# A change to a kernel

A Trainium2 kernel in raw Bass. Each change is traced through the code before it is run; then its result is given, and at the end why.

## The inputs

The reference program's inputs, by name, type and shape:

~~~text
x: float32 [16, 128, 128]
ctx_1024: float32 [16, 128, 128]
g_xattn: float32 [4]
g_ffn: float32 [4]
L0_xattn_W_proj: float32 [128, 128]
L0_xattn_b_proj: float32 [128]
L0_ffn_Wg: float32 [128, 8]
L0_ffn_W1: float32 [8, 128, 256]
L0_ffn_W2: float32 [8, 128, 256]
L0_ffn_W3: float32 [8, 256, 128]
L1_xattn_gamma_x: float32 [128]
L1_xattn_beta_x: float32 [128]
L1_xattn_gamma_l: float32 [128]
L1_xattn_beta_l: float32 [128]
L1_xattn_Wq: float32 [128, 512]
L1_xattn_Wkv: float32 [128, 1024]
L1_xattn_Wo: float32 [512, 128]
L1_ffn_router_w: float32 [16, 128]
L1_ffn_router_bias: float32 [16]
L1_ffn_up_proj: float32 [16, 128, 64]
L1_ffn_gate_proj: float32 [16, 128, 64]
L1_ffn_down_proj: float32 [16, 64, 128]
L1_ffn_sh_gate: float32 [128, 128]
L1_ffn_sh_up: float32 [128, 128]
L1_ffn_sh_down: float32 [128, 128]
L2_xattn_W_q: float32 [128, 128]
L2_xattn_b_q: float32 [128]
L2_xattn_W_k: float32 [128, 128]
L2_xattn_b_k: float32 [128]
L2_xattn_W_v: float32 [128, 128]
L2_xattn_b_v: float32 [128]
L2_xattn_W_out: float32 [128, 128]
L2_xattn_b_out: float32 [128]
L2_ffn_W_r: float32 [128, 128]
L2_ffn_W_k: float32 [128, 128]
L2_ffn_W_v: float32 [128, 128]
L2_ffn_mu_r: float32 [128]
L2_ffn_mu_k: float32 [128]
L3_xattn_Wq: float32 [128, 128]
L3_xattn_bq: float32 [128]
L3_xattn_Wk: float32 [128, 128]
L3_xattn_bk: float32 [128]
L3_xattn_Wv: float32 [128, 128]
L3_xattn_bv: float32 [128]
L3_xattn_Wo: float32 [128, 128]
L3_xattn_bo: float32 [128]
L3_ffn_Wr: float32 [8, 128]
L3_ffn_W1: float32 [8, 512, 128]
L3_ffn_b1: float32 [8, 512]
L3_ffn_W2: float32 [8, 128, 512]
L3_ffn_b2: float32 [8, 128]
~~~

## The kernel

This version passes the check below. Parts that the changes do not touch are left out, as marked.

~~~python
import concourse.bass as bass
from concourse import mybir
from contextlib import ExitStack
import numpy as np
FP32 = mybir.dt.float32
BF16 = mybir.dt.bfloat16
FP32R = mybir.dt.float32r
U32 = mybir.dt.uint32
I32 = mybir.dt.int32
ALU = mybir.AluOpType
ACT = mybir.ActivationFunctionType
AX = mybir.AxisListType
B, T, D = 16, 128, 128
EPS = 1e-5
NH, DH = 16, 8
HG = 4
NG = NH // HG
L1H, L1D = 8, 64
L1P = L1H // 2
INNER = L1H * L1D
WINDOW = 64
MASKED = -1e30
E0, H0 = 8, 256
E1, H1 = 16, 64
E3, M3 = 8, 512
TOP_SHIFTS = 5
SHARE = B * T
REGIONS = (E0 + 1, E1 + 1)
LINE = D + 4
RING = 8
LINES = 6
TAGS = 8192
PARTS = (0, 2, 6, 11, B)
# ... lines 34 to 36 left out
CONSTS = [("ident", 128), ("cos", T), ("sin", T), ("headmask", HG), ("earlier", T), ("mirror", T),
          ("column", 2 * B - 1), ("mean", B), ("window", T), ("countdown0", E0), ("countdown1", E1), ("owner", B)]
# ... lines 39 to 45 left out
def width(parts):
    return sum(n for _, n in parts)
def views(tile, parts):
    at, out = 0, {}
# ... lines 50 to 53 left out
def split(ap, b):
    return ap.rearrange("p (a b) -> p a b", b=b)
def over(ap, n, axis):
    p, a = ap.shape
    return ap.unsqueeze(axis).broadcast_to([p, n, a] if axis == 1 else [p, a, n])
# ... lines 59 to 62 left out
def wait(eng, sem, value):
    if not isinstance(value, int) or value > 0:
        eng.wait_ge(sem, value)
# ... lines 66 to 75 left out
class Semaphores:
    pass
# ... lines 78 to 83 left out
        self.nc, self.core, self.held, self.following, self.cleared = nc, core, [], [], False
    def new(self, prefix, text, following=False):
        made = [self.nc.alloc_semaphore(f"{prefix}_{name}") for name in text.split()]
        if following:
            self.following += made
        else:
            self.held += made
        return made
# ... lines 92 to 96 left out
        self.core.used = self.following + ([] if self.cleared else self.held)
# ... lines 98 to 104 left out
class Core:
    pass
def set_up(nc, ctx, k, a):
    def sb(name, shape, dt=FP32):
        return ctx.enter_context(nc.sbuf_tensor(name, shape, dt))
    k.x = sb("x_tok", [T, B, D])
    k.ctx = sb("ctx_tok", [T, B, D])
    k.ctxT = sb("ctx_feat", [D, B, T])
    k.xT = sb("xhat_feat", [D, B, T])
    k.rows_t = sb("rows", [128, width(ROWS)])
    k.rows = views(k.rows_t, ROWS)
    k.cols_t = sb("cols", [128, width(COLS)])
    k.cols = views(k.cols_t, COLS)
    k.consts_t = sb("consts", [128, width(CONSTS)])
    k.c = views(k.consts_t, CONSTS)
    k.maskb = sb("mask_bias", [128, 128 + 4 * T], BF16)
# ... lines 121 to 133 left out
    k.experts1 = sb("experts_f1", [128, E1, 2 * H1 + D])
    k.line = sb("routed_lines", [T, LINES, 2, LINE])
# ... lines 136 to 141 left out
    k.ones = sb("ones_and_earlier", [T, 2, T], BF16)
    k.count = sb("expert_numbers", [T, E1])
    k.limits = sb("block_limits", [T, SHARE // T])
    k.upto = sb("up_to", [T, E1])
    k.numbers = sb("block_numbers", [T, 2, 2 * SHARE // T + E1 - 1])
    k.mine = sb("spare_lines", [T, RING])
    k.prod = sb("picked_slots", [T, 2, E1])
    k.late = sb("late_results", [T, 2, 2, LINE])
    k.tg = sb("tanh_gates", [128, 8])
    k.tgb = sb("gated_bias", [128, 3, D])
    k.omu = sb("one_minus_mu", [128, 2])
    k.half = sb("half_and_eps", [128, 2])
    k.logits = sb("logits", [128, B, E1])
# ... lines 155 to 158 left out
    k.to = sb("block_to", [T, RING], U32)
    k.small = sb("small", [128, 256])
    k.bank = ctx.enter_context(nc.psum_tensor("banks", [128, 8, 512], FP32))
def scratch(nc, ctx, k):
    k.e, k.pT, k.work, k.mid = (ctx.enter_context(nc.sbuf_tensor(name, shape, FP32)) for name, shape in (
# ... lines 164 to 171 left out
    t.gate = split(e[:, 1536:1536 + 2 * 512], 512)
    t.hidT = split(e[:, 2560:2560 + 3 * 512], 512)
    t.weights = split(w[:, 2048:2048 + COPIES * 512], 512)
    t.hid = split(w[:, 0:3 * T], T)
    t.y = split(w[:, 1024:2048], D)
    t.both = w[:, 2048:2048 + B * 2 * D].rearrange("p (b j d) -> p b j d", b=B, j=2)
# ... lines 178 to 198 left out
def routing_steps(nc, k, s, ld, n, layer):
# ... lines 200 to 226 left out
    def begin(pool):
        nc.gpsimd.iota(k.hist[:, 0, 0:n], [[SHARE // T, n]], base=0, channel_multiplier=0,
                       allow_small_or_imprecise_dtypes=True).then_inc(s.marked, 1)
        nc.gpsimd.memset(k.hist[:, 1, 0:n], 0.0).then_inc(s.marked, 1)
        if layer == 2:
            nc.gpsimd.iota(k.marks[:, :, :], [[2 * T, B], [1, 2]], base=TAGS, channel_multiplier=2,
                           allow_small_or_imprecise_dtypes=True).then_inc(s.marked, 1)
        pool.wait_ge(s.marked, 3 if layer == 2 else 2)
    def count(pool, b):
# ... lines 236 to 258 left out
def late_steps(nc, k, s, ld, layer):
# ... lines 260 to 267 left out
    def add_late(dve, b):
        wait(dve, ld.late[b % 2], 32 * (B // 2 * layer + b // 2 + 1))
        for j in range(2):
            wait(dve, s.half, b + 1) if j else None
            nc.vector.scalar_tensor_tensor(k.x[:, b, :], k.late[:, b % 2, j, 0:D], k.shares[:, j, b:b + 1], k.x[:, b, :],
                                           ALU.mult, ALU.add).then_inc(s.late if j else s.half, 1)
# ... lines 274 to 277 left out
def norm_scratch(tile, at_):
    st = split(tile[:, at_:at_ + 12], 6)
# ... lines 280 to 358 stand in the diff
     s.o, s.oTp, s.xh2, s.xT2, s.xh, s.xTp, s.vpad, s.pv, s.oT, s.out, s.logits, s.xhT,
     s.qkv, s.max, s.recip, s.biased, s.padded, s.kept) = sems.new(tag, """
        q keys shifted scores ots added logits_out xs2 otr exp pT ptr o oTp xh2 xT2 xh xTp vpad pv
        oT out logits xhT qkv max recip biased padded kept""")
    c, cols = k.c, k.cols
    bank = k.bank
    MA, MB, PT = 6, 7, 4
# ... lines 366 to 376 left out
    vtok = k.values2 if project else k.ctx
    mx = split(k.small[:, 0:2 * NH], NH)
    rc = k.small[:, 32:48]
    first = norm_scratch(k.small, 64)
    second = norm_scratch(k.small, 96)
    s1, s2 = norm_names(sems, tag + "_in"), norm_names(sems, tag + "_out")
    if w_gate is not None:
# ... lines 384 to 389 stand in the diff
        ahead_names(sems, tag, s)
        products, add_bias, copy_keys, done = context_steps(nc, k, s, ld, "wk3", "b3k", "wv3", "b3v", k.keys3, k.values3,
                                                            (0, 1, 2, 3, 4, 5, 7, 6))
    stats1, dev1, norm1 = layer_norm_steps(nc, k, s1, *first)
    stats2, dev2, norm2 = layer_norm_steps(nc, k, s2, *second)
    with nc.Block() as block:
        @block.sync
# ... lines 397 to 402 stand in the diff
                        for i in range(3):
                            sp.dma_start(k.experts0[:, :, 256 * i:256 * i + 256],
                                         split(a.weights[1][:, 2048 * i:2048 * i + 2048], 256)).then_inc(ld.weights[1], 16)
                        sp.dma_start(a.weight_tiles[2][:, :], a.weights[2]).then_inc(ld.weights[2], 16)
                    from_ = (part if part <= E0 else part - REGIONS[0]) * SHARE
                    lines = region[from_:from_ + SHARE, :].rearrange("(p q) d -> p (q d)", p=128)
                    for i in range(2):
                        sp.dma_start(lines[:, i * half:i * half + half],
                                     k.mid[:, 0:half]).then_inc(ld.empty[part > E0], 16)
# ... lines 412 to 415 left out
                for half in range(2):
                    sp.dma_start(k.experts1[0:H1, :, 2 * H1:].rearrange("h (e two) d -> h e two d", two=2)[:, :, half, :],
                                 a.down[half].rearrange("e h d -> h e d")).then_inc(ld.weights[3], 16)
                for n in (4, 5):
                    sp.dma_start(a.weight_tiles[n][:, :], a.weights[n]).then_inc(ld.weights[n], 16)
                then.sync(sp)
        @block.tensor
        def _(pe):
            def scores(first):
                def stage(b, sl):
# ... lines 426 to 431 stand in the diff
                                                kx[rows_, sl, :, :].rearrange("p j t -> p (j t)"),
                                                start=True, stop=not masked)
                    if masked:
                        for g in range(first, first + 2):
                            for near, far in ((0, WINDOW), (WINDOW, 0)):
                                rows_ = slice(near, near + WINDOW)
                                last = nc.tensor.matmul(split(bank[rows_, g, :], T)[:, :, far:far + WINDOW],
                                                        k.maskb[rows_, near:near + WINDOW],
                                                        split(k.maskb[rows_, 128:], T)[:, :, far:far + WINDOW],
# ... lines 441 to 443 left out
            def output_transpose(b, sl):
# ... lines 445 to 449 left out
                for g in range(NG):
                    last = nc.tensor.transpose(bank[:, MB, g * 128:(g + 1) * 128], ots[:, g * 128:(g + 1) * 128],
                                               c["ident"])
                last.then_inc(s.otr, 1)
            def probs(first):
                def stage(b, sl):
                    wait(pe, s.exp, b + 1)
                    for g in range(first, first + 2):
# ... lines 458 to 463 stand in the diff
                                                       k.e[:, sl, h * T:(h + 1) * T], c["ident"])
                        last.then_inc(s.ptr, 1)
                return stage
            def out_T(b, sl):
                wait(pe, s.o, b + 1)
                nc.tensor.transpose(bank[:, MB, 0:T], o, c["ident"]).then_inc(s.oTp, 1)
            def next_T(b, sl):
# ... lines 471 to 473 left out
                    wait(pe, s.logits_out, b)
                wait(pe, s.xs2, b)
# ... lines 476 to 481 stand in the diff
                wait(pe, s.q, b)
                if not project:
                    wait(pe, s.picked, b - 6)
                nc.tensor.transpose(bank[:, MA, 0:T], xh[:, sl, :], c["ident"]).then_inc(s.xTp, 1)
            def pv(b, sl):
                wait(pe, s.pT, b * NG + NG)
                wait(pe, s.vpad, b + 1)
                for g in range(NG):
                    for j in range(HG):
                        h = g * HG + j
                        last = nc.tensor.matmul(bank[32 * j:32 * j + 32, PT, g * T:(g + 1) * T], vpad[:, sl, h, :],
# ... lines 493 to 500 stand in the diff
                                 start=True, stop=True).then_inc(s.logits, 1)
# ... lines 502 to 525 stand in the diff
                    nc.vector.tensor_reduce(mx[:, sl, 8 * half:8 * half + 8],
                                            bank[:, 2 * half:2 * half + 2, :].rearrange("p g (j t) -> p (g j) t", j=HG),
                                            AX.X, ALU.max).then_inc(s.max, 1)
                return stage
            def shift(half):
                def stage(b, sl):
                    wait(dve, s.max, b * 2 + (half + 1))
                    wait(dve, s.ptr, b * NG - NG)
                    nc.vector.tensor_tensor(split(k.e[:, sl, 1024 * half:1024 * half + 1024], T),
# ... lines 535 to 544 left out
            def add(b, sl):
# ... lines 546 to 559 left out
                wait(dve, s.added, b + 1)
                stats2(dve, at(k.x, b), sl, b + 1, s.xh2)
            def norm_out(b, sl):
# ... lines 563 to 568 stand in the diff
            walk(dve, [(shift(1), 4), (norm_in, 1), (stats_in, 0), (maximum(0), 3), (add, 6), (shift(0), 3),
                  (maximum(1), 3), (divide, 5)]
                 if project else
                 [(shift(1), 5), (stats_in, 0), (chosen, 9), (norm_out, 8), (add, 7), (maximum(0), 4),
                  (stats_out, 7), (shift(0), 4), (placed, 9), (maximum(1), 4), (divide, 6), (norm_in, 1)])
            if not project:
                then.vector(dve)
        @block.gpsimd
        def _(pool):
            def dev_in(b, sl):
# ... lines 579 to 592 stand in the diff
                nc.gpsimd.tensor_copy(vpad[:, sl, :, 0:DH], split(at(vtok, b), DH)).then_inc(s.vpad, 1)
            def counted(b, sl):
                if b < B - 1:
                    count(pool, b)
            def sent(b, sl):
                if b == 0:
                    pool.wait_ge(ld.empty[0], 32 * (E0 + 1))
                send(pool, b)
# ... lines 601 to 611 stand in the diff
        def _(act):
            def exps(b, sl):
                wait(act, s.shifted, b * 2 + 2)
                nc.scalar.activation(k.e[:, sl, :], k.e[:, sl, :], ACT.Exp, scale=float(1 / np.sqrt(DH))).then_inc(s.exp, 1)
            def probs_out(b, sl):
# ... lines 617 to 621 left out
            def out_T(b, sl):
# ... lines 623 to 625 left out
            def next_T(b, sl):
# ... lines 627 to 629 left out
            def in_T(b, sl):
# ... lines 631 to 633 left out
            def queries(b, sl):
# ... lines 635 to 639 left out
                if project:
                    nc.scalar.activation(qT[:, sl, :], bank[:, MA, 128:256], ACT.Identity, bias=cols["b_q"]).then_inc(s.q, 1)
                else:
                    nc.scalar.activation(qT[:, sl, :], bank[:, MA, 0:T], ACT.Copy).then_inc(s.q, 1)
            def outputs(b, sl):
                wait(act, s.pv, b + 1)
                wait(act, s.otr, b)
                nc.scalar.activation(ots, bank[:, PT, :], ACT.Copy).then_inc(s.ots, 1)
            def logits(b, sl):
# ... lines 649 to 659 stand in the diff
    bank = k.bank
    def products(pe):
        pe.wait_ge(ld.weights[4], 16)
        for q in range(4):
            for b in range(4 * q, 4 * q + 4):
                last = nc.tensor.matmul(bank[:, banks[q], (b % 4) * T:(b % 4 + 1) * T], k.ctxT[:, b, :], k.w[value_weight],
                                        start=True, stop=True)
            last.then_inc(s.ahead_v, 1)
# ... lines 668 to 687 left out
def latent_attention(nc, sems, k, ld, following):
# ... lines 689 to 691 left out
     s.logits, s.inv, s.max, s.nmax, s.xh, s.kept, s.halved) = sems.new("a1", """
        ch lh v inT q k_ctx k_lat exp scores k1 kvT t1 k3 t2 q1 v1 norm pT oT ptr pv added logits_out
        out xh2 xs2 xT2 logits inv max nmax xh kept halved""")
    c, cols, bank, w = k.c, k.cols, k.bank, k.work
    MA, MB, PT = 6, 7, 4
# ... lines 697 to 711 left out
    choose, place, rank, begin, count, mark, send = routing_steps(nc, k, s, ld, E1, 1)
    then = following(s)
    s.half, s.late = sems.new("a1", "half late")
# ... lines 715 to 719 left out
    tg = k.tg[:, 1:2]
# ... lines 721 to 726 left out
        def _(sp):
            sems.clear_last(sp)
            then.sync(sp)
# ... lines 730 to 735 left out
                nc.tensor.transpose(bank[:, MA, 0:T], ch[:, sl, :], c["ident"])
                nc.tensor.transpose(bank[:, MA, T:2 * T], lh[:, sl, :], c["ident"]).then_inc(s.inT, 1)
            def scores(group):
                def stage(b, sl):
                    wait(pe, s.q, b + 1)
                    wait(pe, s.k_ctx, b + 1)
                    wait(pe, s.k_lat, b + 1)
                    wait(pe, s.exp, L1H * b)
                    for dims in range(2):
                        for r in range(4):
                            rows_ = slice(32 * r, 32 * r + 32)
                            last = nc.tensor.matmul(bank[:, r, group * 256:group * 256 + 256],
                                                    qT[rows_, sl, 2 * dims + group, :], kT[rows_, sl, 2 * dims + group, :],
                                                    start=dims == 0, stop=dims == 1)
                    last.then_inc(s.scores, 1)
                return stage
# ... lines 752 to 768 left out
            def probs(g0):
                def stage(b, sl):
                    for g in range(g0, g0 + 2):
                        wait(pe, s.norm, b * L1H + 2 * g + 2)
                        wait(pe, s.pT, b * 4 + (g - 1))
                        if g == 0:
                            wait(pe, s.oT, b)
                        for j in range(4):
                            n = g * 4 + j
                            last = nc.tensor.transpose(bank[:, PT + g % 2, j * T:(j + 1) * T],
                                                       k.e[:, sl, n * T:(n + 1) * T], c["ident"])
                        last.then_inc(s.ptr, 1)
                return stage
# ... lines 782 to 808 left out
                nc.tensor.transpose(bank[:, MB, 128:256], k.line[:, b % LINES, 0, 0:D], c["ident"]).then_inc(s.xT2, 1)
# ... lines 810 to 850 left out
                nc.vector.tensor_tensor(split(t2, T), split(bank[:, MA, :], T), over(c["sin"], L1P, 1),
                                        ALU.mult).then_inc(s.t2, 1)
# ... lines 853 to 941 left out
            def probs(g0):
                def stage(b, sl):
                    for g in range(g0, g0 + 2):
                        wait(act, s.ptr, b * 4 + (g + 1))
                        if g == 0:
                            wait(act, s.pv, b)
                        nc.scalar.activation(k.pT[:, g * 512:(g + 1) * 512], bank[:, PT + g % 2, :],
                                             ACT.Copy).then_inc(s.pT, 1)
                return stage
# ... lines 951 to 998 left out
    (s.sums, s.steps, s.share, s.share_exp, s.xT, s.xT_out, s.up, s.hidT, s.y, s.y_out) = sems.new(tag, """
        sums steps share share_exp xT xT_out up hidT y y_out""", True)
# ... lines 1001 to 1006 left out
        (s.b2, s.to, s.scaled, s.summed) = sems.new(tag, "b2 to scaled summed", True)
        both = sems.new(tag, "both0 both1 both2 both3 both4 both5 both6 both7", True)
    got, put = ld.got, ld.put
    got_from = [blocks_stored(layer, slot) for slot in range(RING)]
    bank, nb = k.bank, tile.blocks
# ... lines 1012 to 1029 left out
        _, values = nc.values_load_multi_w_load_instructions(ap, engines=(kind,), min_val=0, max_val=top,
                                                             skip_runtime_bounds_check_because=why)
# ... lines 1032 to 1113 left out
        for i, part in enumerate(picks):
# ... lines 1115 to 1136 left out
                nc.tensor.matmul(bank[:, 6, :], k.c["ident"], k.consts_t[:, 0:512], start=True, stop=True)
# ... lines 1138 to 1143 left out
            nc.tensor.transpose(bank[:, m % 2, 0:T], tile.got[:, m % RING, 0:D], k.c["ident"]).then_inc(s.xT, 1)
# ... lines 1145 to 1296 left out
        part = lambda j: k.top8[:, :, j:j + 1].rearrange("p b o -> p (b o)")
# ... lines 1298 to 1374 left out
    def gpsimd(pool):
        if linear:
            for slot in range(LINES):
                pool.wait_ge(ld.sent[slot], lines_sent(layer + 1, slot))
            pool.wait_ge(s.steps, LINES_AT)
            if shared:
                pool.wait_ge(s.sg, 4)
            sems.clear_own(pool)
        if narrow:
            copied = copy_weights(pool, mybir.EngineType.Pool, nc.gpsimd.tensor_copy, [], 1)
            pool.wait_ge(s.steps, OFFS)
            for m in range(nb):
                copied(m)
        for m in range(0 if linear else nb):
            pool.wait_ge(s.to, m + 1)
            pool.wait_ge(s.y_out, m + 1)
            nc.gpsimd.indirect_dma_start(k.results, bass.IndirectOffsetOnAxis(k.to[:, m % RING:m % RING + 1], 0),
                                         tile.y[:, m % RING, :], None).then_inc(put[m % RING], 16)
# ... lines 1393 to 1400 left out
    c, cols, bank, w = k.c, k.cols, k.bank, k.work
# ... lines 1402 to 1407 left out
    tg = k.tg[:, 6:7]
    with nc.Block() as block:
        @block.sync
        def _(sp):
            sems.clear_last(sp)
        @block.tensor
        def _(pe):
            def in_T(b, sl):
                wait(pe, s.xh, b + 1)
                wait(pe, s.xs, b - 1)
                nc.tensor.transpose(bank[:, sl, 0:T], xh[:, sl, :], c["ident"]).then_inc(s.xT, 1)
            def project(b, sl):
                wait(pe, s.scaled, 4)
                wait(pe, s.xs, b + 1)
                wait(pe, s.kr, b - 1)
                now, past = xs[:, sl, 1:T + 1], xs[:, sl, 0:T]
                nc.tensor.matmul(bank[:, 2 + sl, 0:D], now, wr_now, start=True, stop=False)
                nc.tensor.matmul(bank[:, 2 + sl, 0:D], past, wr_past, start=False, stop=True)
                nc.tensor.matmul(bank[:, 2 + sl, D:2 * D], wk_now, now, start=True, stop=False)
                nc.tensor.matmul(bank[:, 2 + sl, D:2 * D], wk_past, past, start=False, stop=True).then_inc(s.rk, 1)
            def value(b, sl):
                wait(pe, s.ka, b + 1)
                wait(pe, s.tt, b - 1)
                nc.tensor.matmul(bank[:, 4 + sl, 0:D], ka[:, sl, :], k.w["wv"], start=True, stop=True).then_inc(s.kv, 1)
            walk(pe, [(value, 4), (project, 2), (in_T, 0)])
        @block.scalar
        def _(act):
            for to, weight, share in ((wr_now, "wr", cols["mu_r"]), (wr_past, "wr", k.omu[:, 0:1]),
                                      (wk_now, "wk", cols["mu_k"]), (wk_past, "wk", k.omu[:, 1:2])):
                nc.scalar.activation(to, k.w[weight], ACT.Copy, scale=share).then_inc(s.scaled, 1)
            act.wait_ge(s.cleared, 1)
            def in_T(b, sl):
                wait(act, s.xT, b + 1)
                wait(act, s.rk, b - 1)
                nc.scalar.activation(xs[:, sl, 1:T + 1], bank[:, sl, 0:T], ACT.Copy).then_inc(s.xs, 1)
            def gates(b, sl):
                wait(act, s.rk, b + 1)
                wait(act, s.tt, b - 1)
                wait(act, s.ka, b - 1)
                nc.scalar.activation(sg[:, sl, :], bank[:, 2 + sl, 0:D], ACT.Sigmoid).then_inc(s.sg, 1)
                nc.scalar.activation(kr[:, sl, :], bank[:, 2 + sl, D:2 * D], ACT.Relu).then_inc(s.kr, 1)
            walk(act, [(gates, 2), (in_T, 0)])
        @block.gpsimd
        def _(pool):
            nc.gpsimd.memset(xs, 0.0).then_inc(s.cleared, 1)
            pool.wait_ge(s.cleared, 1)
            def dev_in(b, sl):
                dev(pool, sl, b + 1)
            def square(b, sl):
                wait(pool, s.kr, b + 1)
                wait(pool, s.kv, b - 1)
                nc.gpsimd.tensor_tensor(ka[:, sl, :], kr[:, sl, :], kr[:, sl, :], ALU.mult).then_inc(s.ka, 1)
            walk(pool, [(square, 5), (dev_in, 0)])
        @block.vector
        def _(dve):
            def stats_in(b, sl):
                stats(dve, at(k.x, b), sl, b + 1, s.xh)
            def norm_in(b, sl):
                wait(dve, s.xT, b - 1)
                norm(dve, xh[:, sl, :], at(k.x, b), sl, b + 1).then_inc(s.xh, 1)
            def gated(b, sl):
                wait(dve, s.kv, b + 1)
                wait(dve, s.sg, b + 1)
                wait(dve, s.added, b - 1)
                nc.vector.tensor_tensor(tt[:, sl, :], bank[:, 4 + sl, 0:D], sg[:, sl, :], ALU.mult).then_inc(s.tt, 1)
            def add(b, sl):
                wait(dve, s.tt, b + 1)
                wait(dve, s.xh, b + 1)
                nc.vector.scalar_tensor_tensor(at(k.x, b), tt[:, sl, :], tg, at(k.x, b), ALU.mult,
                                               ALU.add).then_inc(s.added, 1)
            walk(dve, [(add, 7), (gated, 6), (stats_in, 0), (norm_in, 1)])
# ... lines 1479 to 1486 left out
    c, cols, bank, w = k.c, k.cols, k.bank, k.work
# ... lines 1488 to 1498 left out
        for part in parts:
# ... lines 1500 to 1510 left out
                nc.tensor.transpose(bank[:, sl, 0:T], xh[:, sl, :], c["ident"]).then_inc(s.xT, 1)
# ... lines 1512 to 1537 left out
            nc.tensor.transpose(bank[:, 5, 128:128 + B], eq, c["ident"][0:B, 0:B]).then_inc(s.eqT, 1)
            pe.wait_ge(s.eqT_out, 1)
            nc.tensor.matmul(bank[0:B, 5, 256:256 + T], eqT, c["earlier"], start=True, stop=True).then_inc(s.rank, 1)
            mirror(2)
            pe.wait_ge(s.ex, 1)
            nc.tensor.transpose(bank[:, 6, 128:128 + B], ex, c["ident"][0:B, 0:B]).then_inc(s.exT, 1)
# ... lines 1544 to 1569 left out
        def _(pool):
            def dev_in(b, sl):
                dev(pool, sl, b + 1)
            def bias(b, sl):
                wait(pool, s.xh, b + 1)
                nc.gpsimd.tensor_tensor(at(k.x, b), at(k.x, b), k.tgb[:, 2, :], ALU.add).then_inc(s.biased, 1)
            walk(pool, [(dev_in, 0), (bias, 2)])
        @block.sync
        def _(sp):
            sems.clear_last(sp)
            def send(b, sl):
                wait(sp, s.g2, b + 1)
                dst = scratch_g[b] if isinstance(b, int) else scratch_g[bass.ds(b, 1)].rearrange("o t n -> (o t) n")
                sp.dma_start(dst, g2[:, sl, :, :].rearrange("p r t -> p (r t)")).then_inc((s.sent0, s.sent1)[sl], 16)
            row = 2 * T
            def load(b, sl):
                sp.wait_ge((s.sent0, s.sent1)[sl], 8 * (b - sl) + 16)
                if b >= 4:
                    sp.wait_ge(skewed[b % 4], 16 * (b // 4))
                sp.dma_start(skew[:, b, :], bass.AP(scratch_g.tensor, b * T * row,
                                                    [[row + 1, T], [1, T]])).then_inc(skewed[b % 4], 16)
            walk(sp, [(send, 0), (load, 2)])
            sp.wait_ge(s.cr2, 1)
            sp.dma_start(scratch_c, cr2.rearrange("p r t -> p (r t)")).then_inc(s.sent_c, 16)
            sp.wait_ge(s.sent_c, 16)
            load_circulants(sp, (0, 2))
# ... lines 1596 to 1639 left out
def roll_block(nc, sems, k, ld, following):
    s = Semaphores()
    (s.xs2, s.agg_out, s.agg, s.added, s.out, s.xh2, s.xT2, s.logits_out, s.logits) = sems.new("r3", """
        xs2 agg_out agg added out xh2 xT2 logits_out logits""")
    c, bank, w = k.c, k.bank, k.work
# ... lines 1645 to 1649 left out
    choose, place, rank, begin, count, mark, send = routing_steps(nc, k, s, ld, E3, 2)
    then = following(s)
    st, mv, rstd = split(k.small[:, 0:24], 6), split(k.small[:, 24:32], 2), split(k.small[:, 32:40], 2)
    stats, dev, norm = layer_norm_steps(nc, k, so, st, mv, rstd)
    tg = k.tg[:, 3:4]
    with nc.Block(no_gpsimd_drain=True) as block:
        @block.sync
        def _(sp):
            sems.clear_last(sp)
            then.sync(sp)
        @block.gpsimd
        def _(pool):
            def sent(b, sl):
                send(pool, b)
            def deviations(b, sl):
                if b % 2 == 0:
                    two = slice(b % 4, b % 4 + 2)
                    wait(pool, so.var_eps, b + 2)
                    wait(pool, s.xh2, b - 2)
                    nc.gpsimd.tensor_tensor(rstd[:, two, 1:2], rstd[:, two, 0:1],
                                            k.half[:, 0:1].unsqueeze(1).broadcast_to([T, 2, 1]), ALU.pow).then_inc(so.rstd, 2)
            begin(pool)
            walk(pool, [(deviations, 0), (sent, 2)])
            then.gpsimd(pool)
        @block.tensor
        def _(pe):
# ... lines 1676 to 1688 left out
                nc.tensor.transpose(bank[:, 4 + sl, 0:T], k.line[:, b % LINES, 0, 0:D], c["ident"]).then_inc(s.xT2, 1)
# ... lines 1690 to 1692 left out
            def logits(b, sl):
# ... lines 1694 to 1699 left out
        def _(act):
# ... lines 1701 to 1704 left out
            def next_T(b, sl):
# ... lines 1706 to 1708 left out
            def logits(b, sl):
# ... lines 1710 to 1719 left out
        def _(dve):
            def add(b, sl):
# ... lines 1722 to 1749 left out
def flamingo_layers(nc, a, out, until=8):
    ctx = ExitStack()
    with ctx:
        k = Core()
        k.used = []
        set_up(nc, ctx, k, a)
        scratch_g = nc.dram_tensor("shifted_rows", [B, T, 2 * T], FP32, kind="Internal").ap()
# ... lines 1757 to 1762 stand in the diff
        ld.weights = [ctx.enter_context(nc.semaphore(f"dma_{name}")) for name, _ in a.weight_parts]
        w = k.w
        ld.sent = [ctx.enter_context(nc.semaphore(f"dma_lines_{n}")) for n in range(LINES)]
        ld.put = [ctx.enter_context(nc.semaphore(f"dma_results_{n}")) for n in range(RING)]
        ld.got = [ctx.enter_context(nc.semaphore(f"dma_blocks_{n}")) for n in range(RING)]
        ld.stored = [ctx.enter_context(nc.semaphore(f"dma_sorted_{n}")) for n in range(RING)]
        ld.late = [ctx.enter_context(nc.semaphore(f"dma_late_{n}")) for n in range(2)]
        ld.circ = [ctx.enter_context(nc.semaphore(f"dma_circulants_{n}")) for n in range(4)]
        ld.empty = [ctx.enter_context(nc.semaphore(f"dma_empty_{n}")) for n in range(2)]
        a.out = out
        k.regions = [nc.dram_tensor(f"routed_region_{n}", [parts * SHARE, LINE], FP32, kind="Internal").ap()
# ... lines 1774 to 1781 stand in the diff
                                     nc, sems, k, "f0", a, ld, 0, E0, H0, True, k.experts0.rearrange("p e n -> p (e n)"),
                                     None, k.tg[:, 4:5], (ld.weights[1], 48), routed, 4))
        with Sublayer(nc, k) as sems:
            latent_attention(nc, sems, k, ld, lambda routed: expert_layer(
                nc, sems, k, "f1", a, ld, 1, E1, H1, True, k.experts1[:, :, :].rearrange("p e n -> p (e n)"),
                None, k.tg[:, 5:6], (ld.weights[3], 80), routed, 4))
        with Sublayer(nc, k) as sems:
            small_head_attention(nc, sems, k, "a2", None, False, True, w["wo2"], k.tg[:, 2:3], k.tgb[:, 1, :],
# ... lines 1790 to 1798 left out
        with nc.Block(no_gpsimd_drain=True) as block:
            @block.sync
            def _(sp):
                for sem in k.used:
                    sp.sem_clear(sem)
                sp.wait_ge(ld.out, 128)
                for n, count in ((0, 16), (1, 48), (2, 16), (3, 80), (4, 16), (5, 16)):
                    sp.wait_ge(ld.weights[n], count)
# ... lines 1807 to 1811 left out
def shape_constants():
# ... lines 1813 to 1817 left out
    sin = np.tile(np.sin(angles) * np.where(d < L1D // 2, -1.0, 1.0)[:, None], (2, 1))
# ... lines 1819 to 1821 left out
    consts = [np.eye(128), cos, sin, (p % 32) // DH == np.arange(HG)[None, :], p < t, (p + t) % 128 == 0, column,
              np.full((128, B), 1.0 / B), np.where(np.abs(p - t) > WINDOW, MASKED, 0.0), np.tile(np.arange(E0, 0, -1.0), (128, 1)), np.tile(np.arange(E1, 0, -1.0), (128, 1)),
              p // E3 == np.arange(B)[None, :]]
    consts = cat(CONSTS, [np.asarray(x, np.float32) for x in consts])
    return consts
def kernel(**inputs):
# ... lines 1828 to 1837 left out
    weights = [
# ... lines 1839 to 1848 left out
    cols = [i[n].reshape(128, 1) for n in ("L1_xattn_gamma_x", "L1_xattn_beta_x", "L1_xattn_gamma_l", "L1_xattn_beta_l",
                                           "L2_xattn_b_q", "L2_xattn_b_k", "L2_ffn_mu_r", "L2_ffn_mu_k", "L3_xattn_bq",
                                           "L3_xattn_bk")]
    cols.append(i["L3_ffn_b1"].reshape(E3 * M3 // 128, 128).T)
    rows = [i["g_xattn"], i["g_ffn"], i["L1_ffn_router_bias"], i["L0_xattn_b_proj"], i["L2_xattn_b_v"], i["L2_xattn_b_out"],
            i["L3_xattn_bv"], i["L3_xattn_bo"]]
    consts = shape_constants()
# ... lines 1856 to 1865 left out
    a.x, a.ctx, a.rows, a.cols, a.consts, a.down, a.b2_3 = (
        dram[name] for name in ("x", "ctx", "rows", "cols", "consts", "down", "b2_3"))
# ... lines 1868 to 1872 left out
~~~

## The check

Each version is built for the chip and then run in the instruction-level simulator with its race detector on. The run must end, and the outputs must be finite and agree with the reference within bounds. A version can fail by a data race, a semaphore race, a deadlock, NaN or inf, wrong values, a read of memory that it has not written, or a refusal by the build. The simulator fills memory that was never written with NaN and refuses most reads of bytes that still belong to an earlier tile.

## Change 1, to the kernel above

~~~diff
--- before.py
+++ after.py
@@ -280,79 +280,98 @@
     mv = split(tile[:, at_ + 12:at_ + 16], 2)
     rstd = split(tile[:, at_ + 16:at_ + 20], 2)
     return st, mv, rstd
-def load_block(nc, sems, k, a, ld):
-    s = Semaphores()
-    (s.zeroed, s.tanh, s.transposed, s.ctxT, s.ready, s.empty, s.order) = sems.new("load", """
-        zeroed tanh transposed ctxT ready empty order""")
+def opening_steps(nc, k, s, ld, a):
     c, rows = k.c, k.rows
-    with nc.Block() as block:
-        @block.sync
-        def _(sp):
-            sp.dma_start(k.consts_t[:, :], a.consts).then_inc(ld.consts, 16)
-            for q in range(4):
-                sp.dma_start(k.ctx[:, 4 * q:4 * q + 4, :],
-                             a.ctx[4 * q:4 * q + 4].rearrange("b t d -> t b d")).then_inc(ld.ctx[q], 16)
-        @block.scalar
-        def _(act):
-            act.dma_start(k.cols_t[:, :], a.cols).then_inc(ld.rows, 16)
-            act.dma_start(k.rows_t[:, :], a.rows.partition_broadcast(128)).then_inc(ld.rows, 16)
-            act.dma_start(a.weight_tiles[0][:, :], a.weights[0]).then_inc(ld.weights[0], 16)
-            for q in range(4):
-                act.dma_start(k.x[:, 4 * q:4 * q + 4, :],
-                              a.x[4 * q:4 * q + 4].rearrange("b t d -> t b d")).then_inc(ld.x[q], 16)
-            act.wait_ge(ld.rows, 32)
-            nc.scalar.activation(k.tg[:, :], rows["gates"], ACT.Tanh).then_inc(s.tanh, 1)
-            for g in range(4):
-                act.wait_ge(s.transposed, g + 1)
-                nc.scalar.activation(k.ctxT[:, 4 * g:4 * g + 4, :].rearrange("p a b -> p (a b)"),
-                                     k.bank[:, g, :], ACT.Copy).then_inc(s.ctxT, 1)
-        @block.tensor
-        def _(pe):
-            pe.wait_ge(ld.consts, 16)
-            pe.wait_ge(ld.rows, 32)
-            for b in range(B):
-                if b % 4 == 0:
-                    pe.wait_ge(ld.ctx[b // 4], 16)
-                last = nc.tensor.transpose(k.bank[:, b // 4, (b % 4) * T:(b % 4 + 1) * T], k.ctx[:, b, :], c["ident"])
-                if b % 4 == 3:
-                    last.then_inc(s.transposed, 1)
-        @block.gpsimd
-        def _(pool):
-            iota = lambda ap, pattern, up: nc.gpsimd.iota(ap, pattern, base=0, channel_multiplier=up,
-                                                          allow_small_or_imprecise_dtypes=True)
-            iota(k.count[:, :], [[1, E1]], 0).then_inc(s.ready, 1)
-            iota(k.limits[:, :], [[T, SHARE // T]], SHARE).then_inc(s.ready, 1)
-            iota(k.upto[:, :], [[1, E1]], -1).then_inc(s.order, 1)
-            iota(k.numbers[:, 0, :], [[1, k.numbers.shape[2]]], 0).then_inc(s.ready, 1)
-            iota(k.numbers[:, 1, :], [[T, k.numbers.shape[2]]], 0).then_inc(s.ready, 1)
-            iota(k.mine[:, :], [[T, RING]], 1).then_inc(s.ready, 1)
-            pool.wait_ge(s.order, 1)
-            nc.gpsimd.tensor_scalar(k.upto[:, :], k.upto[:, :], 0.0, None, ALU.is_ge).then_inc(s.ready, 1)
-            pool.wait_ge(ld.consts, 16)
-            pool.wait_ge(ld.rows, 32)
-            for q in range(4):
-                pool.wait_ge(ld.ctx[q], 16)
-        @block.vector
-        def _(dve):
-            nc.vector.memset(k.mid[:, :], 0.0).then_inc(s.empty, 1)
-            nc.vector.memset(k.experts1[H1:128, :, 2 * H1:], 0.0).then_inc(s.ready, 1)
-            nc.vector.memset(k.ones[:, 0, :], 1.0).then_inc(s.ready, 1)
-            nc.vector.memset(k.line[:, :, :, :], 0.0).then_inc(s.ready, 1)
-            nc.vector.memset(k.half[:, 0:1], -0.5).then_inc(s.zeroed, 1)
-            nc.vector.memset(k.half[:, 1:2], EPS).then_inc(s.zeroed, 1)
-            dve.wait_ge(s.tanh, 1)
-            dve.wait_ge(ld.consts, 16)
-            nc.vector.tensor_copy(k.maskb[:, 0:128], c["ident"]).then_inc(s.ready, 1)
-            nc.vector.tensor_copy(k.ones[:, 1, :], c["earlier"]).then_inc(s.ready, 1)
-            for first in (0, L1D):
-                sin = c["sin"][first:first + L1D // 2, :]
-                nc.vector.tensor_scalar(sin, sin, -1.0, None, ALU.mult).then_inc(s.ready, 1)
-            nc.vector.tensor_copy(split(k.maskb[:, 128:], T), over(c["window"], HG, 1)).then_inc(s.ready, 1)
-            dve.wait_ge(ld.rows, 32)
-            for n, (name, gate) in enumerate((("b_proj", 0), ("b_out", 2), ("b3o", 3))):
-                nc.vector.tensor_scalar(k.tgb[:, n, :], rows[name], k.tg[:, gate:gate + 1], None,
-                                        ALU.mult).then_inc(s.ready, 1)
-            nc.vector.tensor_scalar(k.omu[:, :], k.cols_t[:, 6:8], -1.0, 1.0, ALU.mult, ALU.add).then_inc(s.ready, 1)
+    head_at = 3 * T
+    mask_at = next(sum(n for _, n in CONSTS[:i]) for i, (name, _) in enumerate(CONSTS) if name == "window")
+    part = lambda tensor, q: tensor[4 * q:4 * q + 4].rearrange("b t d -> t b d")
+    def constants(queue, from_, to, signal):
+        queue.dma_start(k.consts_t[:, from_:to], a.consts[:, from_:to]).then_inc(signal, 16)
+    def load_context(queue, q):
+        queue.dma_start(k.ctx[:, 4 * q:4 * q + 4, :], part(a.ctx, q)).then_inc(ld.ctx[q], 16)
+    def load_x(queue, q):
+        queue.dma_start(k.x[:, 4 * q:4 * q + 4, :], part(a.x, q)).then_inc(ld.x[q], 16)
+    def sync(sp):
+        constants(sp, 0, T, ld.ident)
+        load_context(sp, 0)
+        constants(sp, mask_at, mask_at + T, ld.window)
+        for q in (1, 2, 3):
+            load_context(sp, q)
+        constants(sp, T, head_at, ld.consts)
+        constants(sp, head_at + HG, mask_at, ld.consts)
+        constants(sp, mask_at + T, width(CONSTS), ld.consts)
+        load_x(sp, 2)
+        load_x(sp, 3)
+        sp.wait_ge(s.empty, 1)
+    def scalar(act):
+        load_x(act, 0)
+        constants(act, head_at, head_at + HG, ld.headmask)
+        load_x(act, 1)
+        act.dma_start(k.rows_t[:, :], a.rows.partition_broadcast(128)).then_inc(ld.rows, 16)
+        act.dma_start(a.weight_tiles[0][:, :], a.weights[0]).then_inc(ld.weights[0], 16)
+        act.dma_start(k.cols_t[:, :], a.cols).then_inc(ld.rows, 16)
+    def gates(act):
+        act.wait_ge(ld.rows, 32)
+        nc.scalar.activation(k.tg[:, :], rows["gates"], ACT.Tanh).then_inc(s.tanh, 1)
+    def turn_context(pe, q):
+        pe.wait_ge(ld.ctx[q], 16)
+        wait(pe, s.ctxT, q - 1)
+        for b in range(4 * q, 4 * q + 4):
+            last = nc.tensor.transpose(k.bank[:, 4 + q % 2, (b % 4) * T:(b % 4 + 1) * T], k.ctx[:, b, :], c["ident"])
+        last.then_inc(s.ctx_turned, 1)
+    def copy_context(act, q):
+        act.wait_ge(s.ctx_turned, q + 1)
+        nc.scalar.activation(k.ctxT[:, 4 * q:4 * q + 4, :].rearrange("p a b -> p (a b)"), k.bank[:, 4 + q % 2, :],
+                             ACT.Copy).then_inc(s.ctxT, 1)
+    def gpsimd(pool):
+        iota = lambda ap, pattern, up: nc.gpsimd.iota(ap, pattern, base=0, channel_multiplier=up,
+                                                      allow_small_or_imprecise_dtypes=True)
+        iota(k.count[:, :], [[1, E1]], 0).then_inc(s.numbered, 1)
+        iota(k.limits[:, :], [[T, SHARE // T]], SHARE).then_inc(s.numbered, 1)
+        iota(k.upto[:, :], [[1, E1]], -1).then_inc(s.order, 1)
+        iota(k.numbers[:, 0, :], [[1, k.numbers.shape[2]]], 0).then_inc(s.numbered, 1)
+        iota(k.numbers[:, 1, :], [[T, k.numbers.shape[2]]], 0).then_inc(s.numbered, 1)
+        iota(k.mine[:, :], [[T, RING]], 1).then_inc(s.numbered, 1)
+        pool.wait_ge(s.order, 1)
+        nc.gpsimd.tensor_scalar(k.upto[:, :], k.upto[:, :], 0.0, None, ALU.is_ge).then_inc(s.numbered, 1)
+        pool.wait_ge(s.numbered, 6)
+        nc.gpsimd.memset(k.experts1[H1:128, :, 2 * H1:], 0.0).then_inc(s.numbered, 1)
+        pool.wait_ge(s.numbered, 7)
+        pool.wait_ge(ld.headmask, 16)
+        pool.wait_ge(s.halves, 2)
+    def vector(dve):
+        nc.vector.memset(k.half[:, 0:1], -0.5).then_inc(s.halves, 1)
+        nc.vector.memset(k.half[:, 1:2], EPS).then_inc(s.halves, 1)
+        nc.vector.memset(k.mid[:, :], 0.0).then_inc(s.empty, 1)
+    def mask(dve):
+        dve.wait_ge(ld.ident, 16)
+        nc.vector.tensor_copy(k.maskb[:, 0:128], c["ident"]).then_inc(s.masked, 1)
+        dve.wait_ge(ld.window, 16)
+        nc.vector.tensor_copy(split(k.maskb[:, 128:], T), over(c["window"], HG, 1)).then_inc(s.masked, 1)
+    def lines(dve):
+        nc.vector.memset(k.line[:, :, :, :], 0.0).then_inc(s.lines, 1)
+    def gated(pool):
+        pool.wait_ge(s.tanh, 1)
+        for n, (name, gate) in enumerate((("b_proj", 0), ("b_out", 2), ("b3o", 3))):
+            nc.gpsimd.tensor_scalar(k.tgb[:, n, :], rows[name], k.tg[:, gate:gate + 1], None,
+                                    ALU.mult).then_inc(s.gated, 1)
+        pool.wait_ge(s.gated, 3)
+    def ranking(pool):
+        pool.wait_ge(ld.consts, 48)
+        nc.gpsimd.memset(k.ones[:, 0, :], 1.0).then_inc(s.ready, 1)
+        nc.gpsimd.tensor_copy(k.ones[:, 1, :], c["earlier"]).then_inc(s.ready, 1)
+        pool.wait_ge(ld.rows, 32)
+        nc.gpsimd.tensor_scalar(k.omu[:, :], k.cols_t[:, 6:8], -1.0, 1.0, ALU.mult, ALU.add).then_inc(s.ready, 1)
+        pool.wait_ge(s.ready, 3)
+        for n, first in enumerate((0, L1D)):
+            sin = c["sin"][first:first + L1D // 2, :]
+            nc.gpsimd.tensor_scalar(sin, sin, -1.0, None, ALU.mult).then_inc(s.ready, 1)
+            pool.wait_ge(s.ready, 4 + n)
+    steps = Core()
+    steps.sync, steps.scalar, steps.gates, steps.gpsimd = sync, scalar, gates, gpsimd
+    steps.vector, steps.lines, steps.mask, steps.gated, steps.ranking = vector, lines, mask, gated, ranking
+    steps.turn_context, steps.copy_context = turn_context, copy_context
+    return steps
 def small_head_attention(nc, sems, k, tag, src, masked, project, w_out, tg, tgb, w_gate, n_gate, ld, a, following=None):
     s = Semaphores()
     (s.q, s.keys, s.shifted, s.scores, s.ots, s.added, s.logits_out, s.xs2, s.otr, s.exp, s.pT, s.ptr,
@@ -384,6 +403,11 @@
         routing_names(sems, tag, s)
         choose, place, rank, begin, count, mark, send = routing_steps(nc, k, s, ld, n_gate, 0)
         then = following(s)
+    if not project:
+        (s.empty, s.tanh, s.numbered, s.order, s.halves, s.masked, s.gated, s.ready, s.ctxT, s.ctx_turned,
+         s.lines) = sems.new(tag, """
+            empty tanh numbered order halves masked gated ready ctxT ctx_turned lines""")
+        first_load = opening_steps(nc, k, s, ld, a)
     if project:
         s.half, s.late = sems.new(tag, "half late")
         fetch, add_late = late_steps(nc, k, s, ld, 1)
@@ -397,6 +421,7 @@
         def _(sp):
             sems.clear_last(sp)
             if not project:
+                first_load.sync(sp)
                 half = SHARE // 128 * LINE // 2
                 for part, region in enumerate([k.regions[0]] * REGIONS[0] + [k.regions[1]] * REGIONS[1]):
                     if part == E0 + 1:
@@ -426,6 +451,8 @@
                     wait(pe, s.q, b + 1)
                     wait(pe, s.keys, b + 1)
                     wait(pe, s.shifted, b * 2 + (first // 2 - 1))
+                    if masked and b == 0 and first == 0:
+                        pe.wait_ge(s.masked, 2)
                     for g in range(first, first + 2):
                         rows_ = slice(32 * g, 32 * g + 32)
                         last = nc.tensor.matmul(bank[:, g, :], qT[rows_, sl, :],
@@ -458,6 +485,8 @@
                         wait(pe, s.pT, b * NG + (g - 1))
                         if g == 0:
                             wait(pe, s.ots, b)
+                        if not project and b == 0 and g == 0:
+                            pe.wait_ge(s.ctxT, 4)
                         for j in range(HG):
                             h = g * HG + j
                             last = nc.tensor.transpose(bank[:, PT + g % 2, j * T:(j + 1) * T],
@@ -476,6 +505,8 @@
                 nc.tensor.transpose(bank[:, MB, 256:256 + T], k.line[:, b % LINES, 0, 0:D], c["ident"]).then_inc(s.xT2, 1)
             def ranks(b, sl):
                 wait(pe, s.q, min(b + 7, B))
+                if not project and b == 0:
+                    pe.wait_ge(s.ready, 2)
                 rank(pe, b, bank[:, MA, 256:256 + n_gate])
             def in_T(b, sl):
                 wait(pe, s.xh, b + 1)
@@ -493,8 +524,13 @@
                                                 k.pT[:, h * T:(h + 1) * T], start=True, stop=True)
                 last.then_inc(s.pv, 1)
             def out(b, sl):
+                if not project and b == 0:
+                    pe.wait_ge(ld.weights[0], 16)
                 wait(pe, s.oT, b + 1)
                 nc.tensor.matmul(bank[:, MB, 128:256], oT, w_out, start=True, stop=True).then_inc(s.out, 1)
+            def context(b, sl):
+                for q in ((1,), (2, 3))[b] if b < 2 else ():
+                    first_load.turn_context(pe, q)
             def logits(b, sl):
                 wait(pe, s.xs2, b + 1)
                 nc.tensor.matmul(bank[:, MB, 384:384 + n_gate], xs2[:, sl, :], w_gate,
@@ -502,24 +538,32 @@
             def qkv(b, sl):
                 wait(pe, s.xhT, b + 1)
                 nc.tensor.matmul(bank[:, MA, 128:256], k.w["wq2"], xhT[:, sl, :], start=True, stop=True).then_inc(s.qkv, 1)
-            pe.wait_ge(ld.weights[4 if project else 0], 16)
             if project:
+                pe.wait_ge(ld.weights[4], 16)
                 products(pe)
                 done(pe)
+            else:
+                pe.wait_ge(ld.ident, 16)
+                first_load.turn_context(pe, 0)
             walk(pe, [(out_T, 5), (scores(0), 2), (qkv, 1), (out, 5), (pv, 4), (scores(2), 2),
                   (probs(0), 3), (output_transpose, 4), (probs(2), 3), (in_T, 0)]
                  if project else
-                 [(pv, 3), (in_T, 0), (next_T, 5), (scores(2), 1), (ranks, 6), (logits, 5), (probs(0), 2),
+                 [(pv, 3), (in_T, 0), (context, 0), (next_T, 5), (scores(2), 1), (ranks, 6), (logits, 5), (probs(0), 2),
                   (output_transpose, 3), (probs(2), 2), (out_T, 3), (scores(0), 0), (out, 3)])
             if not project:
                 then.tensor(pe)
         @block.vector
         def _(dve):
+            if not project:
+                first_load.vector(dve)
             nc.vector.memset(vpad, 0.0).then_inc(s.padded, 1)
             dve.wait_ge(s.padded, 1)
             nc.vector.memset(vpad[:, :, :, DH:DH + 1], 1.0).then_inc(s.padded, 1)
             if project:
                 add_bias(dve)
+            else:
+                first_load.lines(dve)
+                first_load.mask(dve)
             def maximum(half):
                 def stage(b, sl):
                     wait(dve, s.scores, b * 2 + (half + 1))
@@ -563,6 +607,8 @@
                 line_free(dve, s, ld, 0, b)
                 norm2(dve, k.line[:, b % LINES, :, 0:D], over(k.x[:, b, :], 2, 1), sl, b + 1).then_inc(s.xh2, 1)
             def chosen(b, sl):
+                if b == 0:
+                    dve.wait_ge(s.numbered, 7)
                 choose(dve, b)
             def placed(b, sl):
                 place(dve, b, bank[:, MA, 256:256 + n_gate])
@@ -579,14 +625,21 @@
                 dev1(pool, sl, b + 1)
             def bias(b, sl):
                 wait_apart(pool, k, s.xh, b + 1)
+                if not project and b == 0:
+                    first_load.gated(pool)
                 nc.gpsimd.tensor_tensor(at(k.x, b), at(k.x, b), tgb, ALU.add).then_inc(s.biased, 1)
             def dev_out(b, sl):
                 dev2(pool, sl, b + 1)
             def spread_keys(b, sl):
                 wait_apart(pool, k, s.scores, b * 2 - 2)
+                if not project:
+                    wait(pool, s.ctxT, b // 4 + 1)
                 keys = at(k.keys2 if project else k.ctxT, b)
                 nc.gpsimd.tensor_tensor(kx[:, sl, :, :], over(keys, HG, 1), over(c["headmask"], T, 2),
                                         ALU.mult).then_inc(s.keys, 1)
+            def ranking(b, sl):
+                if b == 0:
+                    first_load.ranking(pool)
             def spread_values(b, sl):
                 wait(pool, s.padded, 2)
                 wait_apart(pool, k, s.pv, b - 1)
@@ -601,11 +654,12 @@
             def fetched(b, sl):
                 fetch(pool, b)
             if not project:
+                first_load.gpsimd(pool)
                 begin(pool)
             walk(pool, [(fetched, -1), (dev_in, 0), (spread_values, 3), (spread_keys, 1), (bias, 4)]
                  if project else
                  [(dev_in, 0), (dev_out, 6), (bias, 2), (sent, 8), (spread_values, 2), (counted, 7),
-                  (spread_keys, 1)])
+                  (spread_keys, 1), (ranking, 5)])
             if not project:
                 then.gpsimd(pool)
         @block.scalar
@@ -649,11 +703,19 @@
                 wait_apart(act, k, s.logits, b + 1)
                 nc.scalar.activation(at(k.logits, b)[:, 0:n_gate], bank[:, MB, 384:384 + n_gate],
                                      ACT.Copy).then_inc(s.logits_out, 1)
+            def context(b, sl):
+                for q in ((1,), (2, 3))[b] if b < 2 else ():
+                    first_load.copy_context(act, q)
+                if b == 1:
+                    first_load.gates(act)
             if project:
                 copy_keys(act)
+            else:
+                first_load.scalar(act)
+                first_load.copy_context(act, 0)
             walk(act, [(queries, 1), (outputs, 4), (probs_out, 3), (in_T, 0), (out_T, 4), (exps, 2)]
                  if project else
-                 [(logits, 6), (probs_out, 3), (out_T, 4), (exps, 2), (next_T, 5), (outputs, 3), (queries, 0)])
+                 [(logits, 6), (probs_out, 3), (out_T, 4), (exps, 2), (next_T, 5), (outputs, 3), (queries, 0), (context, 0)])
             if not project:
                 then.scalar(act)
 def context_steps(nc, k, s, ld, key_weight, key_bias, value_weight, value_bias, keys, values, banks):
@@ -1757,6 +1819,8 @@
         scratch_c = nc.dram_tensor("circulant_rows", [B, 2 * T], FP32, kind="Internal").ap()
         ld = Semaphores()
         ld.consts, ld.rows, ld.out = (ctx.enter_context(nc.semaphore(f"dma_{name}")) for name in ("consts", "rows", "out"))
+        ld.ident, ld.window, ld.headmask = (ctx.enter_context(nc.semaphore(f"dma_{name}"))
+                                            for name in ("ident", "window", "headmask"))
         ld.ctx = [ctx.enter_context(nc.semaphore(f"dma_ctx_{n}")) for n in range(4)]
         ld.x = [ctx.enter_context(nc.semaphore(f"dma_x_{n}")) for n in range(4)]
         k.passed = ctx.enter_context(nc.semaphore("passed"))
@@ -1774,8 +1838,6 @@
                      for n, parts in enumerate(REGIONS)]
         k.results = nc.dram_tensor("expert_results", [RING * T + 2 * SHARE, D], FP32, kind="Internal").ap()
         scratch(nc, ctx, k)
-        with Sublayer(nc, k) as sems:
-            load_block(nc, sems, k, a, ld)
         with Sublayer(nc, k) as sems:
             small_head_attention(nc, sems, k, "a0", None, True, False, w["w_proj"], k.tg[:, 0:1], k.tgb[:, 0, :],
                                  w["wg0"], E0, ld, a, lambda routed: expert_layer(
~~~

### Trace

1. Hunks, in order.
   - `load_block` is replaced by `opening_steps`: constants are loaded in six DMAs on `ld.ident`, `ld.window`, `ld.headmask` and `ld.consts`. Context transposes use banks 4 and 5. Several memsets and scalings move from VectorE to GpSimd.
   - `small_head_attention` makes 11 semaphores for `a0` and calls `first_load`.
   - SP runs `first_load.sync`.
   - PE gains waits on `masked`, `ctxT`, `ready` and `weights[0]`, and a `context` stage.
   - DVE gains `vector`, `lines`, `mask` and a `numbered` wait.
   - Pool gains `gated`, a `ctxT` wait, the `ranking` stage and `gpsimd`.
   - ACT gains the DMAs, `copy_context` and `gates`.
   - Three DMA semaphores are added, and the load Sublayer with its block-end barrier goes.

2. Do the six column ranges cover `consts_t`? ident 0:128, cos 128:256, sin 256:384, headmask 384:388, earlier to 516, mirror to 644, column (31) to 675, mean to 691, window 691:819. The DMAs are 0:128, 128:384, 384:388, 388:691, 691:819 and 819:end. There is no gap and no overlap. Three of them increment `ld.consts`, total 48, and the only printed wait is `pool.wait_ge(ld.consts, 48)`, the full sum. The Trainium skill's DMA page says only the full count means all data landed; this wait meets that.

3. Bank 4/5 hazards. Quarter 0 goes to bank 4, 1 to bank 5, 2 to bank 4, 3 to bank 5. `wait(pe, s.ctxT, q - 1)` gives q=2: `ctxT` 1 and q=3: `ctxT` 2, so each bank is reused only after ACT has copied it. `probs(0)` at b=0 is the first attention writer of bank `PT`=4, and it has `pe.wait_ge(s.ctxT, 4)`. `pv`, also in bank 4, waits for `pT`, which follows `probs`. Scores use banks 0 to 3; MA and MB are 6 and 7. No collision.

4. Does the start deadlock? PE: ident, turn 0, then step 0: `in_T(0)`, turn 1, `scores(0)(0)`. ACT: copy 0, `queries(0)`, copy 1. Pool step 0: `dev_in(0)`; step 1: `dev_in(1)`, `spread_keys(0)` with `ctxT` 1. That gives PE `keys` 1. DVE has given `masked` 2 before its walk.
   PE step 1: `in_T(1)`, turns 2 and 3, `scores(2)(0)`, `scores(0)(1)`, which needs `keys` 2. Pool step 2 runs `bias(0)` before `spread_keys(1)`, and `gated` there waits for `tanh`. ACT gives `tanh` in `context(1)`, after `queries(1)` and copies 2 and 3. Those need only PE work listed before `scores(0)(1)`. No cycle closes.
   `exps(0)` is ACT step 2, after `ctxT` 4, so `probs(0)(0)` is fed.

5. Can `ranks(0)` hang on `ready` 2? It is PE step 6, after `scores(2)(5)`, which needs `keys` 6 from Pool step 6. `ranking(0)` is at Pool step 5, earlier. Pool step 5 otherwise needs `pv` 2 for `spread_values(3)`, and `pv(1)` is PE step 4. It closes. A later step-10 trip adds nothing, since `ranking` acts at b=0 only.

6. Removed waits: Pool reads `k.ctx` in `spread_values(b)` with no `ld.ctx` wait. `spread_keys(b)` runs one Pool step earlier (delay 1 against 2) and waits `ctxT` b//4+1. For b=15 that is 4, whose copy follows the transposes behind `pe.wait_ge(ld.ctx[q], 16)`. The order holds transitively.

7. `k.tgb` and `rows`: `gated` waits `tanh`, which ACT issues after `ld.rows` 32, the full sum of two DMAs. Pool then waits `gated` 3 before `bias` reads. `tg` in DVE `add(0)`, DVE step 7: DVE step 6 `norm_in(5)` depends on Pool `dev_in(5)`, after `gated`. Ordered, if `norm` waits the reciprocal from `dev` as `deviations` and its semaphores suggest; its lines are left out.

8. Counts on `numbered`: iotas count, limits, two numbers and mine give 5, the `is_ge` gives 6, the memset 7. The waits at 6 and 7 match; `order` guards `upto`. All come from Pool. `halves` reaches 2 on DVE before Pool's wait. `ready` reaches 1, 2, 3, then 4 and 5 with waits 4+n. PE's wait for 2 needs memset and copy; the third increment comes from the same queue behind them, and every Q7 core takes them in order.

9. Would a constant of `consts_t` that `chosen(0)` read have landed, since its new wait is only `numbered` 7? It is DVE step 9. `norm_in(7)` at step 8 depends on Pool `dev_in(7)`, Pool step 7, after `ranking(0)` waited `ld.consts` 48 at step 5. The order is there by the engine chain.

10. In-place `sin`: two negations of rows 0:32 and 64:96, as before, so values agree. The expert layer's matmul over `consts_t[:, 0:512]` reads them in the same block. If it stands in `then.tensor`, after the walk, PE has met `keys` 16 from Pool step 16, beyond `ready` 5. Its surroundings are left out.

11. `k.line` memset: `s.lines` has no waiter. The first visible writer is `norm_out(0)`, DVE step 8. DVE is strict FIFO, and the later DVE copies give `masked` 2, which PE waits for before `scores`; `maximum(0)` on DVE waits those. So completion returns to DVE before `norm_out(0)`. Likewise `dve.wait_ge(s.padded, 1)` stands behind `k.half` and `k.mid`, so EPS is written. The DMAs from `k.mid` on SP follow `sp.wait_ge(s.empty, 1)`.

12. `maskb` is read in `scores(0)(0)` behind `masked` 2. `w_out` is first read in `out(0)`, step 3, behind `weights[0]`; `logits(0)` with `wg0` is step 5. Headmask is waited by Pool before its walk. `k.x` waits are in left-out `stats_in` lines; the old block never waited `ld.x`, so it did not provide them, and the semaphores per quarter are unchanged.

13. Legality: GpSimd touches only SBUF operands; the `[P,1]` scalar `k.tg` is fp32 and starts on the same partition. The experts1 memset covers rows 64:128, while SP's down-weights write rows 0:64. The a2 call has `masked` False and `project` True, so new tests on b short-circuit there if b is a register.

14. Names: 11 attributes on `s` could collide with left-out `routing_names` or `norm_names`; the printed names (`marked`, `picked`, `half`) differ. Semaphore room cannot be totalled. The old Sublayer's clears go with its semaphores; the new ones are in `held`, cleared with the other `a0` semaphores there.

15. Weighing: no fault is established. The riskiest new access is PE's `probs(0)` writing bank 4 after the context transposes, closed by `pe.wait_ge(s.ctxT, 4)`. Next is the transitive order for `k.line`, closed by the engine chain in step 11. The forecast is a pass, with residual risk of a race in unseen readers.

Verdict before the run: it passes the check (chance of passing: 75 in 100).

### Result

The version passed the check. It also gave the right result on a Trainium2 chip.

## Why change 1 passed

A near version failed with a data race:

~~~text
RaceCondition: Serialization hazard (Pool instruction with Q7 core 4 writing SBUF partitions 64-79 then Pool instruction with Q7 core 0 writing SBUF partitions 64-79): the earlier instruction is Pool instruction #12 and engine Pool is only synchronized with Pool instructions through #8 when the current instruction issues; two Q7 cores both reading, or both writing, the same 16 SBUF partitions at the same time can corrupt data and hang the Pool engine (seen on trn2 hardware). Make the Pool engine wait for the earlier instruction's completion before it issues the current one.
Earlier instruction:
[cut]
~~~

From that version to this one:

~~~diff
--- before.py
+++ after.py
@@ -335,5 +335,7 @@
         pool.wait_ge(s.order, 1)
         nc.gpsimd.tensor_scalar(k.upto[:, :], k.upto[:, :], 0.0, None, ALU.is_ge).then_inc(s.numbered, 1)
+        pool.wait_ge(s.numbered, 6)
         nc.gpsimd.memset(k.experts1[H1:128, :, 2 * H1:], 0.0).then_inc(s.numbered, 1)
+        pool.wait_ge(s.numbered, 7)
         pool.wait_ge(ld.headmask, 16)
         pool.wait_ge(s.halves, 2)
@@ -361,7 +363,9 @@
         pool.wait_ge(ld.rows, 32)
         nc.gpsimd.tensor_scalar(k.omu[:, :], k.cols_t[:, 6:8], -1.0, 1.0, ALU.mult, ALU.add).then_inc(s.ready, 1)
-        for first in (0, L1D):
+        pool.wait_ge(s.ready, 3)
+        for n, first in enumerate((0, L1D)):
             sin = c["sin"][first:first + L1D // 2, :]
             nc.gpsimd.tensor_scalar(sin, sin, -1.0, None, ALU.mult).then_inc(s.ready, 1)
+            pool.wait_ge(s.ready, 4 + n)
     steps = Core()
     steps.sync, steps.scalar, steps.gates, steps.gpsimd = sync, scalar, gates, gpsimd
~~~

The place most likely to break is work given to GpSimd that starts at partition 64. `nc.gpsimd.memset(k.experts1[H1:128, :, 2 * H1:], 0.0)` starts there, so Q7 core 0 writes partitions 64-79. The `k.upto` `tensor_scalar` just before it starts at 0, so core 4 writes those same partitions. The cores are not held to each other by program order.

`pool.wait_ge(s.numbered, 6)` makes the five iotas that increment `s.numbered` and the `tensor_scalar` finish first; the sixth iota was already waited for through `s.order`. `pool.wait_ge(s.numbered, 7)` holds later Pool work behind the memset.

The near version lacked both waits. Its message names core 4, then core 0, both writing partitions 64-79, with Pool synchronised only through #8 when the second issues. The message as shown does not name the lines, but its numbers fit this pair: `pool.wait_ge(s.order, 1)` synchronises Pool with the `k.upto` iota, and the `tensor_scalar` is the fourth Pool instruction after that iota, as #12 is after #8. The `sin` scaling in `ranking` does not fit, because `begin` has by then waited on `s.marked` for Pool instructions issued after the memset.

In `ranking`, the `sin` scaling of rows 64:96 also starts at 64, after `k.ones` and `k.omu` writes that start at 0; `pool.wait_ge(s.ready, 3)` and `pool.wait_ge(s.ready, 4 + n)` separate these. That pair alone was not run.

In the kernel before the change, the memset and the `sin` scaling were on VectorE, so no Q7 core touched them. The rule comes from the message; the core count from the operand's start is a settled fact.

The trace in hindsight. The forecast was right, but no step reached the point that decided the result. Step 8 counted `numbered` to 7 and `ready` to 5 correctly and treated the waits as counts to match. Step 13 noted that the memset covers rows 64:128 without asking which Q7 cores write them. Step 15 named bank 4 as the riskiest access, a different place.

Steps 7, 10, 12 and 14 rested partly on left-out lines, and the step numbers in 4, 5 and 9 on the left-out `walk`. The passing run settles step 14's doubt over names and semaphore room, and step 15's over races in unseen readers, for the simulator's check; the chip run shows only a right result.

To carry over. When a memset or scaling of a partition range that does not start at 0 moves to GpSimd, count its Q7 cores from that start.
